# A change to a kernel

A Trainium2 kernel in raw Bass. Each change is traced through the code before it is run; then its result is given, and at the end why.

## The inputs

From the reference program:

~~~python
kernel_name = 'mk_sandwich_d1_jaxref_r4_f5bb2b'
~~~

The reference program's inputs, by name, type and shape:

~~~text
L0_attn_x: float32 [8, 512, 256]
L0_attn_Wqk_t: float32 [256, 256]
L0_attn_Wv_t: float32 [256, 256]
L0_attn_Wo_t: float32 [256, 256]
L0_attn_tau_t: float32 [16, 1, 1]
L0_attn_Wqk_c: float32 [256, 256]
L0_attn_Wv_c: float32 [256, 256]
L0_attn_Wo_c: float32 [256, 256]
L0_attn_tau_c: float32 [8, 1, 1]
L0_attn_ln1_w: float32 [256]
L0_attn_ln1_b: float32 [256]
L0_attn_ln2_w: float32 [256]
L0_attn_ln2_b: float32 [256]
L0_attn_gamma1: float32 [256]
L0_attn_gamma2: float32 [256]
L0_ffn_w_router: float32 [256, 8]
L0_ffn_w1: float32 [8, 256, 1024]
L0_ffn_b1: float32 [8, 1024]
L0_ffn_w2: float32 [8, 1024, 256]
L0_ffn_b2: float32 [8, 256]
~~~

## The kernel

This version passes the check below. Parts that the changes do not touch are left out, as marked.

~~~python
import collections
import math
import struct
from contextlib import ExitStack
import numpy as np
import concourse.bass as bass
from concourse import mybir
B, N, D = 8, 512, 256
H, DH = 16, 16
CH, CDH = 8, 32
NE, HID = 8, 1024
EPS = 1e-5
P = 128
C = N // P
KC = D // P
TOK = B * N
SUB = 256
HALVES = SUB // P
SUBTILES = (2 * TOK + NE * (SUB - 1)) // SUB
PAIRS = 2 * TOK // (2 * SUB)
SINGLES = SUBTILES - 2 * PAIRS
NUNITS = PAIRS + SINGLES
BEGUN = -(-(2 * N * (B - 2) - NE * (2 * SUB - 1)) // (2 * SUB))
# ... lines 24 to 29 left out
VE = 2 * NE
# ... lines 31 to 43 left out
CONST = {}
# ... lines 45 to 53 left out
VEC = {}
# ... lines 55 to 58 left out
    _at += _width
NVEC = _at
EARLY_AT = {8: ['norm1'], 9: ['z1']}
# ... lines 62 to 68 stand in the diff
STEPS = [name for at in (EARLY_AT, PRE_AT, POST_AT, LAST_AT) for names in at.values() for name in names] + ['tables']
TAIL_AT = {0: [('chan', B - 2)], 2: [('chan_add', B - 2), ('residual', B - 1)], 3: [('untok0', B - 1)], 5: [('untok1', B - 1)],
           6: [('chan_stats', B - 2)], 8: [('proj', B - 1)], 9: [('chan_norm', B - 2)], 10: [('z2', B - 1)],
           11: [('z3t0', B - 2)], 12: [('z3t1', B - 2)], 13: [('logits', B - 2)], 14: [('soft', B - 2), ('top', B - 2)],
           17: [('prefix', B - 2)], 18: [('x2t', B - 1)], 20: [('qkc', B - 1)], 22: [('gram', B - 1)], 24: [('dist', B - 1)],
# ... lines 74 to 80 stand in the diff
    def body(b, par, att=True, early=False, pre=False, post=False, late=None, first=False):
# ... lines 82 to 88 stand in the diff
                        do[name](of, of_par)
            if att:
                do["att_end"](b, par, pos, first)
    body(-2, 0, att=False, early=True)
    body(-1, 1, att=False, early=True, pre=True)
    body(0, 0, early=True, pre=True, first=True)
    body(1, 1, early=True, pre=True, post=True)
    with eng.Fori(0, B // 2 - 2) as lap:
        b = 2 * lap + 2
        body(b, 0, early=True, pre=True, post=True, late=LATE_AT)
# ... lines 99 to 104 left out
    do = dict.fromkeys(STEPS, lambda *_: None)
# ... lines 106 to 110 left out
def at_least(eng, sem, value):
    if not isinstance(value, int) or value > 0:
        eng.wait_ge(sem, value)
def wait_alone(eng, sem, value, spare):
    eng.wait_ge(sem, value)
    eng.sem_inc(spare, 1)
class Chain:
    def __init__(self, eng, sem, per):
        self.eng, self.sem, self.per, self.n, self.b = eng, sem, per, 0, 0
    def did(self, ins):
        ins.then_inc(self.sem, 1)
        self.n += 1
    def at(self, b):
        assert self.n in (0, self.per), (self.n, self.per)
        self.b, self.n = b, 0
    def wait(self, spare=None):
# ... lines 127 to 129 left out
def program(nc, x, weights, vecs, consts, experts1, experts2, out):
    f32, bf16, i32, u32 = mybir.dt.float32, mybir.dt.bfloat16, mybir.dt.int32, mybir.dt.uint32
    ACT, ALU, AX = mybir.ActivationFunctionType, mybir.AluOpType, mybir.AxisListType
    ds = bass.ds
# ... lines 134 to 136 left out
    rows = nc.dram_tensor("expert_rows", (NE * TOK, ROW), f32, kind="Internal").ap()
    ys = nc.dram_tensor("choice_rows", (TOK + DUMPS * P, D), f32, kind="Internal").ap()
    outer = ExitStack()
    with outer:
# ... lines 141 to 144 left out
        sb, _, sem = make(outer)
        alone = sem("alone")
        X = sb("X", [P, B * C, D], f32)
        KT = sb("KT", [P, NCONST], f32)
        COUNT = sb("COUNT", [P, C + 1, NE], f32)
        RI = sb("RI", [P, SUBTILES, HALVES], i32)
        WI = sb("WI", [P, NUNITS], i32)
        OK = sb("OK", [P, SUBTILES, HALVES], f32)
        DUMP = sb("DUMP", [P, SUBTILES, HALVES], f32)
        FE = sb("FE", [P, SUBTILES], f32)
        def const(name):
            a, w = CONST[name]
            return KT[:, a:a + w]
# ... lines 158 to 167 left out
        sb, pb, sem = make(outer)
# ... lines 169 to 177 left out
        SM2 = sb("SM2", [P, 6, C], f32)
        X1 = sb("X1", [P, C, D], f32)
# ... lines 180 to 200 left out
        HALF = sb("HALF", [P, 2, C], f32)
        TAKEN = sb("TAKEN", [P, NE], f32)
        MU = sb("MU", [P, B * C], f32)
        ST = sb("ST", [P, C, 6], f32)
        MV = sb("MV", [P, C, 2], f32)
# ... lines 206 to 208 left out
        TK, TN = Z3T, ON[:, :, :].rearrange("p (m c) e -> p m (c e)", m=KC)
# ... lines 210 to 224 left out
        VA = sb("VA", [P, 2, C, H, 32], f32)
# ... lines 226 to 237 left out
        setup_done, setup_pool, early_links = sem("setup_done"), sem("setup_pool"), sem("early_links")
        pre_links, post_links = sem("pre_links"), sem("post_links")
        z1_ready, rs_ready = sem("z1_ready"), sem("rs_ready")
        qf_ready, sq_ready, qp_ready, np_ready = sem("qf_ready"), sem("sq_ready"), sem("qp_ready"), sem("np_ready")
        pre_full, pre_free = sem("pre_full"), sem("pre_free")
# ... lines 243 to 246 left out
        q_stored, n_stored = [sem("q_stored0"), sem("q_stored1")], sem("n_stored")
        op_loaded = [sem(f"op_loaded{g}") for g in range(GROUPS)]
        s_full, e_ready, pv_done, po_read = sem("s_full"), sem("e_ready"), sem("pv_done"), sem("po_read")
# ... lines 250 to 252 left out
        mb_ready, we_ready, z3_ready, z3t_ready = sem("mb_ready"), sem("we_ready"), sem("z3_ready"), sem("z3t_ready")
        lg_ready, pr_ready, oh_ready, slot_ready = sem("lg_ready"), sem("pr_ready"), sem("oh_ready"), sem("slot_ready")
# ... lines 255 to 266 stand in the diff
        late = Chain(None, late_links, 3 * C + 15)
        def emptied(eng, b, j):
# ... lines 269 to 272 left out
        def load_keys(eng, b, g):
            a, first = operand(OPA, g), g % 2 * 4
            v = qs[g // 2].rearrange("k d h n -> (k d) h n")[:, first:first + 4]
            for at, parts in ((0, 3), (3, 2), (5, 1)):
                eng.dma_start(a[DH * at:DH * (at + parts)], v[0:DH * parts]).then_inc(op_loaded[g], 16)
            eng.wait_ge(n_stored, 16 * (b + 1))
            eng.dma_start(a[6 * DH:6 * DH + 3], ns[:, 4 * g:4 * g + 4, :]).then_inc(op_loaded[g], 16)
        def load_queries(eng, b, g):
            o, first = operand(OPB, g), g % 2 * 4
            for at, part in ((5, 2), (4, 1), (3, 1), (2, 0), (1, 0), (0, 0)):
                eng.dma_start(o[DH * at:DH * at + DH], qs[g // 2][part][:, first:first + 4]).then_inc(op_loaded[g], 16)
            eng.wait_ge(n_stored, 16 * (b + 1))
            eng.dma_start(o[6 * DH + 3:6 * DH + 6], ns[:, 4 * g:4 * g + 4, :]).then_inc(op_loaded[g], 16)
        def others_emptied(pe, b):
            if isinstance(b, int) and b + BEHIND >= B:
                pe.wait_ge(pre_free, PRE_USES * B)
            else:
                pe.wait_ge(pre_free, PRE_USES * (b + BEHIND) + 5)
# ... lines 291 to 296 left out
        def sync_program(sp):
            xv = x.rearrange("(b p c) e -> b p c e", p=P, c=C)
            sp.dma_start(X[:, 0:C, :], xv[0]).then_inc(x_loaded, 16)
# ... lines 300 to 304 left out
            for h in range(H // KC):
                q, g = h % 4, h // 4
                at = 32 * q + DH * g
# ... lines 308 to 314 stand in the diff
                    at_least(sp, op_loaded[g], LOADS * b)
                for k in range(3):
                    sp.dma_start(qs[m][k].rearrange("d h n -> h d n"), QP[:, m, k, :]).then_inc(q_stored[m], 16)
            def store_norms(b):
# ... lines 319 to 321 left out
                sp.dma_start(ns.rearrange("x h n -> h x n"), NP[:, :, :]).then_inc(n_stored, 16)
            def load(b, m):
                wait_alone(sp, q_stored[m], PARTS * (b + 1), alone)
# ... lines 325 to 329 left out
            def clear(b):
                sp.dma_start(rows.rearrange("(e b p r) f -> b p e (r f)", e=NE, b=B, p=P)[ds(b, 1)]
                             .rearrange("a p e f -> (a p) e f"),
                             ZERO[:, :].unsqueeze(1).to_broadcast([P, NE, C * ROW])).then_inc(rows_clear, 16)
            def att(b, par, pos, first):
# ... lines 335 to 338 left out
                if isinstance(b, int) and b == B - 2 and pos == 4:
                    sp.dma_start(ys.rearrange("(p n r) e -> p n (r e)", p=P, r=C),
                                 ZERO[:, 0:C * D].unsqueeze(1).to_broadcast([P, TOK // P // C + DUMPS // C, C * D])).then_inc(choices_clear, 16)
            do = {"att": att}
            def sq(b, par):
                store(b, 0)
                store_norms(b)
                if isinstance(b, int) and b == 0:
                    sp.wait_ge(q_stored[0], PARTS)
# ... lines 348 to 352 left out
        def gpsimd_program(pool):
            g = nc.gpsimd
            two_ones = struct.unpack("<f", struct.pack("<I", 0x3F803F80))[0]
            pool.sem_inc(rows_free, 1)
            g.memset(HALF[:, :, :], -0.5).then_inc(half_ready, 1)
            pool.wait_ge(half_ready, 1)
            g.memset(OPA[6 * DH:KA, :, :].bitcast(f32), two_ones).then_inc(setup_pool, 1)
            pool.wait_ge(setup_pool, 1)
            g.memset(AT[:, :, :], 0.0).then_inc(setup_pool, 1)
            g.memset(ZERO[:, :], 0.0).then_inc(setup_pool, 1)
            g.memset(COUNT[:, :, :], 0.0).then_inc(setup_pool, 1)
            def rest_of_setup():
                pool.wait_ge(z1_ready, 1)
# ... lines 366 to 372 stand in the diff
                    pool.wait_ge(qf_ready, KC * b + m + 1)
                    g.tensor_tensor(SQ[:, m, :], QF[:, m, :], QF[:, m, :], ALU.mult).then_inc(sq_ready, 1)
# ... lines 375 to 391 stand in the diff
                wait_alone(pool, slot_ready, b + 1, alone)
                for c in range(C):
# ... lines 394 to 397 left out
                pool.sem_inc(rows_free, 1)
            do["prefix"] = prefix
            def norm1(b, par):
                if isinstance(b, int) and b == 0:
                    pool.wait_ge(setup_pool, 4)
                pool.wait_ge(var1_ready, b + 1)
                g.tensor_tensor(SM[:, 3, :, :], SM[:, 0, :, :], HALF[:, 0:2, :], ALU.pow).then_inc(root1_ready, 1)
# ... lines 405 to 407 left out
            def proj(b, par):
                pool.wait_ge(var2_ready, b + 1)
                g.tensor_tensor(SM2[:, 3, :], SM2[:, 0, :], HALF[:, 0, :], ALU.pow).then_inc(root2_ready, 1)
            do["proj"] = proj
            def end_root(b, n):
                pool.wait_ge(var3_ready, 2 * b + n + 1)
                g.tensor_tensor(SM2[:, 2, :], SM2[:, 1, :], HALF[:, 0, :], ALU.pow).then_inc(root3_ready, 1)
            def chan(b, par):
                end_root(b, 0)
            do["chan"] = chan
            def chan_stats(b, par):
                end_root(b, 1)
            do["chan_stats"] = chan_stats
            return do
        def scalar_program(act):
# ... lines 423 to 428 stand in the diff
                act.wait_ge(pre_full, PRE_USES * b + j + 1)
            def takep(b, j):
# ... lines 431 to 434 left out
            def xt(k):
                def step(b, par):
                    take(b, k)
                    affine(XT[:, k, :], bank(b, k), vec("ln1_w")[:, k:k + 1], vec("ln1_b")[:, k:k + 1]).then_inc(pre_free, 1)
                return step
            do["xt0"], do["xt1"] = xt(0), xt(1)
            def qk(m):
                def step(b, par):
                    take(b, 2 + m)
                    at_least(act, sq_ready, KC * b)
                    at_least(act, qp_ready, KC * b)
                    at_least(act, q_stored[m], PARTS * b)
                    a.copy(QF[:, m, :], bank(b, 2 + m)).then_inc(qf_ready, 1)
# ... lines 448 to 459 stand in the diff
                        act.wait_ge(q_stored[0], PARTS)
                        load_keys(act, b, 0)
                return step
# ... lines 463 to 479 left out
            def z3t(k):
                def step(b, par):
# ... lines 482 to 485 left out
            def att(b, par, pos, first):
# ... lines 487 to 491 left out
                for i in range(2):
# ... lines 493 to 495 left out
                    a.activation(E[:, s % 2, h, :, :], PS[:, u % 2, :, :], ACT.Exp,
                                 scale=vec("tau_t")[:, 4 * (s // 2) + h:4 * (s // 2) + h + 1]).then_inc(e_ready, 1)
# ... lines 498 to 517 left out
            def soft(b, par):
# ... lines 519 to 522 left out
        def vector_program(dve):
            v = nc.vector
            post.eng = ends.eng = late.eng = dve
            for i in range(2):
                dve.sem_inc(post_free[i], 1)
            def scales():
                dve.wait_ge(v_loaded, 32)
                dve.wait_ge(w_rest, 16 * (1 + H // KC))
                v.tensor_scalar_mul(vec("tau_t"), vec("tau_t"), 2.0 / math.sqrt(DH))
                v.tensor_scalar_mul(vec("tau_c"), vec("tau_c"), 2.0 / math.sqrt(N))
                for k in range(KC):
                    v.tensor_tensor(mat(wo, k), mat(wo, k), vec("gamma1"), ALU.mult)
# ... lines 535 to 541 stand in the diff
                dve.wait_ge(pre_full, PRE_USES * b + j + 1)
            def takep(b, j):
                dve.wait_ge(post_full, POST_USES * b + j + 1)
# ... lines 545 to 548 left out
            def norm1(b, par):
# ... lines 550 to 555 left out
                dve.sem_inc(alone, 1)
                for c in range(C):
                    early.did(v.bn_stats(ST[:, c, :], X[:, ds(C * b + c, 1), :].rearrange("p a e -> p (a e)")))
                early.wait(alone)
                for c in range(C):
                    early.did(v.bn_aggr(MV[:, c, :], ST[:, c, :]))
# ... lines 562 to 568 stand in the diff
                r = SM[:, 3, :, :]
                dve.wait_ge(root1_ready, b + 1)
                at_least(dve, pre_full, PRE_USES * (b - 1) + 2)
# ... lines 572 to 575 left out
                v.tensor_copy(RS[:, ds(C * b, C)], r[:, 0, :]).then_inc(rs_ready, 1)
# ... lines 577 to 579 left out
            def qk(m):
                def step(b, par):
                    if m == 0:
                        pre.at(b)
                    dve.wait_ge(pre_free, PRE_USES * b + 3 + m)
# ... lines 585 to 588 left out
                    v.tensor_tensor(QP[:, m, 2, :], QR[:, m, :], QP[:, m, 1, :], ALU.subtract).then_inc(qp_ready, 1)
                return step
            do["split0"], do["split1"] = qk(0), qk(1)
            def sq(b, par):
                take(b, 4)
                v.tensor_copy(NF[:, 0, :], PA[0:H, :]).then_inc(pre_free, 1)
            do["sq"] = sq
            def parts(b, par):
                dve.wait_ge(pre_free, PRE_USES * b + 5)
# ... lines 598 to 604 left out
                v.tensor_tensor(NP[:, 2, :], NF[:, 1, :], NP[:, 1, :], ALU.subtract).then_inc(np_ready, 1)
            do["np"] = parts
            def untok(m):
                def step(b, par):
# ... lines 609 to 613 left out
                    post.wait()
                    blocks = TK[:, :, :].rearrange("p r (j e) -> p r j e", e=32)
                    post.did(v.reciprocal(REC[:, :, :], blocks[:, :, :, DH]))
                    post.wait()
# ... lines 618 to 620 left out
                    post.wait()
# ... lines 622 to 628 left out
            def post_root(b):
                dve.wait_ge(root2_ready, b + 1)
                return MV2[:, 0, :, :], SM2[:, 3, :]
            def end_root(b, n):
# ... lines 633 to 639 stand in the diff
                                    X1[:, 2 * i:2 * i + 2, :], ALU.add).then_inc(post_free[i], 1)
                emptied(dve, b, 0)
                emptied(dve, b, 1)
                post_stats(lambda c: X1[:, c, :])
# ... lines 644 to 650 left out
            def gram(b, par):
                v.tensor_copy(GS[:, :, :], takep(b, 6)[:, 0:2 * P].rearrange("p (k e) -> p k e", k=2)).then_inc(post_free[0], 1)
                emptied(dve, b, 6)
                v.tensor_tensor(DG[:, :, :], GS[:, :, :], const("ident").unsqueeze(1).to_broadcast([P, 2, P]),
                                ALU.mult).then_inc(dg_ready, 1)
            do["gram"] = gram
            def dist(b, par):
# ... lines 658 to 665 left out
                post.wait()
                for k in range(2):
                    post.did(v.tensor_scalar_mul(L[:, k, :], L[:, k, :], vec("tau_c")[:, k:k + 1]))
                post.wait()
# ... lines 670 to 685 left out
            def chan(b, par):
# ... lines 687 to 694 left out
            def chan_add(b, par):
# ... lines 696 to 701 left out
            def chan_stats(b, par):
# ... lines 703 to 705 left out
            def chan_norm(b, par):
# ... lines 707 to 714 left out
            def logits(b, par):
# ... lines 716 to 725 left out
            def top(b, par):
# ... lines 727 to 746 left out
                late.wait()
                v.tensor_tensor(OH[:, 2, :, :], OH[:, 0, :, :], OH[:, 1, :, :], ALU.add).then_inc(oh_ready, 1)
            do["top"] = top
            def prefix(b, par):
# ... lines 751 to 754 left out
                for c in range(C):
                    late.did(v.tensor_tensor(COUNT[:, c + 1, :], COUNT[:, c, :], PX[:, 1, c, :], ALU.add))
                    late.wait()
                late.did(v.tensor_tensor(RK[:, 0, :, :], COUNT[:, 0:C, :], PX[:, 0, :, :], ALU.add))
                late.wait()
# ... lines 760 to 762 left out
                late.wait()
                for k in range(2):
                    late.did(v.tensor_tensor(RK[:, 1 + k, :, :], RK[:, 0, :, :], OH[:, k, :, :], ALU.mult))
                late.wait()
                late.did(v.reduce_sum(SF[:, :, :], RK[:, 1:3, :, :], AX.X))
                late.wait()
                v.tensor_copy(SLOT[:, :, :], SF[:, :, :]).then_inc(slot_ready, 1)
            do["prefix"] = prefix
            def begin(b, par):
# ... lines 772 to 778 stand in the diff
            do["tables"] = rest
            return do
        def tensor_program(pe):
# ... lines 782 to 842 left out
            def xt(k):
                def step(b, par):
# ... lines 845 to 851 left out
            def qk(m):
                def step(b, par):
# ... lines 854 to 868 left out
            def vv(i):
                def step(b, par):
# ... lines 871 to 943 left out
            def chan(b, par):
# ... lines 945 to 947 left out
            def z3t(k):
                def step(b, par):
# ... lines 950 to 956 left out
            def logits(b, par):
# ... lines 958 to 965 left out
            def prefix(b, par):
# ... lines 967 to 969 left out
                t.matmul(ps[:, 0:C * NE], const("lower"), sel, start=True, stop=True)
                t.matmul(ps[:, C * NE:2 * C * NE], const("ones"), sel, start=True, stop=True).then_inc(late_full, 1)
            do["prefix"] = prefix
# ... lines 973 to 979 stand in the diff
            inner = ExitStack()
            y_sent, y_rows, experts = stage2(nc, make(inner), tables, tables_ready, const, rows, ys, experts1, experts2, begun, PB, X, out)
            inner.close()
            last = stage3(nc, make(apart), X, HALF[:, :, :].rearrange("p a c -> p (a c)"), ys, out, y_sent, y_rows, x_kept)
# ... lines 984 to 1016 left out
def blocks_of(t):
    return 2 * HALVES if t < PAIRS else HALVES
def first_block(t):
    return sum(blocks_of(u) for u in range(t))
def groups_of(t):
    return HID // P if t < PAIRS else HID // P // 2
def first_group(t):
    return sum(groups_of(u) for u in range(t))
# ... lines 1025 to 1027 left out
def fill_begun(nc, dve, table_links, begun_ready, COUNT, const, free, TAKEN, tables):
    v, ALU, AX = nc.vector, mybir.AluOpType, mybir.AxisListType
    RI, WI, OK, DUMP, FE = tables
    U, at = BEGUN, [0]
    def take(*shape):
        n = math.prod(shape)
        at[0] += n
        flat = free[:, at[0] - n:at[0]]
        return flat if len(shape) == 1 else flat.rearrange("p (a b) -> p a b", a=shape[0])
    linked = [0]
    def link(i):
        linked[0] += 1
        i.then_inc(table_links, 1)
        dve.wait_ge(table_links, linked[0])
# ... lines 1042 to 1055 left out
    unit = const("unit")[:, 0:2 * U].rearrange("p (u two) -> p u two", two=2)[:, :, 0]
# ... lines 1057 to 1063 left out
    wide = [P, U, 2 * HALVES]
    link(v.tensor_tensor(RI[:, 0:2 * U, :].rearrange("p (u two) i -> p u (two i)", two=2), place.unsqueeze(2).to_broadcast(wide),
                         const("lanes").unsqueeze(1).to_broadcast(wide), ALU.add))
    link(v.tensor_copy(FE[:, 0:2 * U].rearrange("p (u two) -> p u two", two=2)[:, :, 0], expert))
    link(v.tensor_scalar(WI[:, 0:U], expert, float(P), const("lane"), ALU.mult, ALU.add))
    link(v.memset(OK[:, 0:2 * U, :], 1.0))
# ... lines 1070 to 1076 stand in the diff
    def take(*shape):
        n = math.prod(shape)
        at[0] += n
        flat = free[:, at[0] - n:at[0]]
        if len(shape) == 1:
            return flat
        if len(shape) == 2:
            return flat.rearrange("p (a b) -> p a b", a=shape[0])
        return flat.rearrange("p (a b c) -> p a b c", a=shape[0], b=shape[1])
    linked = [LINKS_BEGUN]
    def link(i):
# ... lines 1088 to 1093 stand in the diff
                                2.0 * SUB, const("regions").rearrange("p (k e) -> p k e", k=2), ALU.mult, ALU.add))
    over, count, kinds = take(NE, STEPS_E), take(NE), take(VE)
    pairs, odd = kinds[:, 0:NE], kinds[:, NE:VE]
    link(v.tensor_tensor(over, more.unsqueeze(2).to_broadcast([P, NE, STEPS_E]),
# ... lines 1098 to 1103 left out
    link(v.tensor_tensor(cube, kinds.unsqueeze(1).to_broadcast([P, VE, VE]),
                         const("before").rearrange("p (v u) -> p v u", v=VE), ALU.mult))
    link(v.reduce_sum(start, cube, AX.X))
    used, whole, from_pair = take(1), start[:, NE:NE + 1], take(1)
    link(v.tensor_tensor(used, start[:, VE - 1:VE], kinds[:, VE - 1:VE], ALU.add))
# ... lines 1109 to 1135 stand in the diff
    link(v.tensor_tensor(held, reached.unsqueeze(2).to_broadcast([P, S, VE]),
                         start.unsqueeze(1).to_broadcast([P, S, VE]), ALU.is_ge))
    for i in range(3):
        yield
# ... lines 1140 to 1142 left out
    first, limit, expert, row = chosen[:, 0, :], chosen[:, 1, :], chosen[:, 2, :], take(S, HALVES)
    wide = [P, S, HALVES]
    link(v.scalar_tensor_tensor(offset, unit, 2.0 * SUB, offset, ALU.mult, ALU.add))
    link(v.tensor_tensor(first, first, offset, ALU.add))
# ... lines 1147 to 1163 stand in the diff
    f32, f32r, i32 = mybir.dt.float32, mybir.dt.float32r, mybir.dt.int32
    ACT, ALU = mybir.ActivationFunctionType, mybir.AluOpType
    IND = bass.IndirectOffsetOnAxis
    RI, WI, OK, DUMP, FE = tables
    sb, pb, sem = made
    HC = HID // P
    PIECES = 4
    PIECE = KC * HID // PIECES
    PIECE_ORDER = (0, 2, 1, 3)
# ... lines 1173 to 1179 stand in the diff
    NT = sb("NT", [P, 3, TB], f32)
    DI = sb("DI", [P, 3, TB], i32)
# ... lines 1182 to 1200 left out
    y_region, y_half, y_ready = sem("y_region"), sem("y_half"), sem("y_ready")
    NOTES = 4
    def turn_blocks(t):
        return sum(blocks_of(u) for u in range(t % 2, t + 1, 2))
# ... lines 1205 to 1224 left out
    def sync(sp):
# ... lines 1226 to 1229 left out
        sp.wait_ge(begun["n_stored"], 16 * B)
        for t in range(NUNITS):
            if t == BEGUN:
                sp.wait_ge(tables_ready, 1)
            row = nc.sync.value_load(WI[0:1, t:t + 1], min_val=0, max_val=(NE - 1) * P)
# ... lines 1235 to 1237 left out
            sp.dma_start(WG1[:, :], experts1[bass.ds(row, P), :]).then_inc(w1_loaded, 16)
            if t == 0:
                sp.wait_ge(begun["s_full"], UNITS * B)
                sp.wait_ge(begun["rows_clear"], 16 * B)
# ... lines 1242 to 1244 left out
            sp.dma_start(WG2[:, :], experts2[bass.ds(row, P), :]).then_inc(w2_loaded, 16)
            if BEGUN <= t < BEGUN + KEPT:
                b = t - BEGUN
                sp.wait_ge(begun["x1_added"], b + 1)
                sp.dma_start(out[b * N:(b + 1) * N].rearrange("(p c) e -> p c e", c=C), X[:, C * b:C * b + C, :]).then_inc(begun["x_kept"], 16)
    def gpsimd(pool, do):
        g = nc.gpsimd
        at_slot = tail(do)
        def gather_rows(t):
            if t == 0:
                pool.wait_ge(begun["begun_ready"], 1)
                pool.wait_ge(begun["pre_full"], PRE_USES * B)
                for m in range(KC):
                    pool.wait_ge(begun["q_stored"][m], PARTS * B)
                pool.wait_ge(begun["n_stored"], 16 * B)
# ... lines 1260 to 1266 stand in the diff
            for i in range(blocks_of(t)):
                b = first_block(t) + i
                g.indirect_dma_start(out=XG[:, t % 2, i, :], out_offset=None, in_=rows,
# ... lines 1270 to 1281 stand in the diff
            n = blocks_of(t)
            pool.wait_ge(g_ready, t + 1)
            pool.wait_ge(w2_loaded, 16 * (t + 1))
            if t == 0:
                pool.wait_ge(begun["pv_done"], SETS * B)
            if t >= 2:
                pool.wait_ge(y_ready, first_block(t - 1))
            g.tensor_tensor(BW[:, t % 2, 0:n, :], WG2[:, HC * D:].unsqueeze(1).to_broadcast([P, n, D]),
                            G[:, t % 2, 0:n].unsqueeze(2).to_broadcast([P, n, D]), ALU.mult).then_inc(b2_ready, 1)
# ... lines 1291 to 1317 left out
    def scalar(act, do):
# ... lines 1319 to 1325 left out
        def bias(t):
# ... lines 1327 to 1350 left out
        def unit0(*_):
            for m in range(KC):
                act.wait_ge(begun["q_stored"][m], PARTS * B)
            act.wait_ge(begun["n_stored"], 16 * B)
# ... lines 1355 to 1380 left out
    def vector(dve, do):
        v = nc.vector
# ... lines 1383 to 1390 stand in the diff
            total, rest = PY[:, i, :], BW[:, t % 2, i, :]
            if joined(t):
                total, rest = sums(i)[:, 0, :], Y[:, t % 2, i, :]
                v.scalar_tensor_tensor(rest, sums(i)[:, 1, :], G[:, t % 2, i:i + 1], BW[:, t % 2, i, :], ALU.mult, ALU.add
                                       ).then_inc(y_half, 1)
                dve.wait_ge(y_half, first_block(t) - first_block(BEGUN) + i + 1)
            v.scalar_tensor_tensor(Y[:, t % 2, i, :], total, G[:, t % 2, i:i + 1], rest, ALU.mult, ALU.add
                                   ).then_inc(y_ready, 1)
        def note(t):
            n, r, s = blocks_of(t), t % 2, subtile_of(t)
            w0, w1, e0, token = (XG[:, r, 0:n, D + i] for i in range(4))
            valid, dump = (x[:, s:s + n // HALVES, :].rearrange("p s i -> p (s i)") for x in (OK, DUMP))
# ... lines 1403 to 1466 left out
    def tensor(pe, do):
# ... lines 1468 to 1470 left out
        def first(t, j):
# ... lines 1472 to 1479 left out
            for c in range(n * j, n * j + n):
                at = c % n * w
# ... lines 1482 to 1487 left out
        def turn(t, k):
            if k == 0:
                pe.wait_ge(x_gathered[t % 2], 16 * turn_blocks(t))
            at_least(pe, x_lo, KC * t + k)
# ... lines 1492 to 1502 stand in the diff
                pe.wait_ge(h_lo, first_group(t) + j + 1)
            if c % 2 == 0:
# ... lines 1505 to 1511 stand in the diff
                    last = m.matmul(sums(i)[:, 0, :], HP[:, 1, at:at + P], W2P[:, c, 0, :], start=False, stop=(c == HC - 1),
                                    skip_group_check=True)
                    continue
                for a, o in terms:
# ... lines 1516 to 1522 stand in the diff
            pe.wait_ge(begun["late_free"], LATE_USES * (B - 2))
            turn(0, 0)
        do["unit0"] = unit0
        do["unit1"] = lambda *_: turn(0, 1)
        def units():
            for t in range(NUNITS):
                for j in range(groups_of(t)):
                    first(t, j)
# ... lines 1531 to 1536 stand in the diff
                        turn(t + 1, 1)
                    at_slot(first_slot(t) + groups_of(t) + c)
# ... lines 1539 to 1541 left out
def stage3(nc, made, X, half, ys, out, y_sent, y_rows, x_kept):
    f32 = mybir.dt.float32
    ACT, ALU = mybir.ActivationFunctionType, mybir.AluOpType
    CHUNKS = [(b, 0, C) for b in range(B - 1)] + [(B - 1, c, C // 2) for c in (0, C // 2)]
    BY_STORE = KEPT
    LAG = 2
    sb, pb, sem = made
# ... lines 1549 to 1551 left out
    MV = sb("MVF", [P, B, C, 2], f32)
    R = sb("RF", [P, 4, B, C], f32)
# ... lines 1554 to 1571 left out
    def gpsimd(pool):
        g = nc.gpsimd
        pool.wait_ge(x_kept, 16 * BY_STORE)
        for i, (b, c, n) in enumerate(CHUNKS):
            var, nmean, r, bias = (R[:, q, b, c:c + n] for q in range(4))
# ... lines 1577 to 1580 left out
            if 1 <= i <= BY_STORE:
                of, at, rows = CHUNKS[i - 1]
                pool.wait_ge(normed, done(i))
                g.dma_start(ov[of][:, at:at + rows, :], T[:, of, at:at + rows, :], accum_op=ALU.add).then_inc(out_added, 16)
    def vector(dve):
        v = nc.vector
        at = [0]
        def link(i):
            at[0] += 1
            i.then_inc(links, 1)
# ... lines 1591 to 1609 left out
    def scalar(act):
        for i, (b, c, n) in enumerate(CHUNKS):
            act.wait_ge(scaled, i + 1)
            for a in range(c, c + n):
                nc.scalar.activation(T[:, b, a, :], YC[:, b, a, :], ACT.Identity, scale=R[:, 2, b, a:a + 1],
                                     bias=R[:, 3, b, a:a + 1]).then_inc(normed, 1)
    return Experts(sync, gpsimd, scalar, vector, None)
def constants():
    a = np.zeros((P, NCONST), np.float32)
    def put(name, value):
        at, w = CONST[name]
# ... lines 1621 to 1630 left out
    put("steps", np.tile(np.arange(STEPS_E) * SUB, NE))
# ... lines 1632 to 1642 left out
def kernel(**inputs):
# ... lines 1644 to 1653 left out
    for name, value in [("gamma1", g["gamma1"]), ("gamma2", g["gamma2"]), ("tau_t", g["tau_t"].reshape(-1)),
# ... lines 1655 to 1658 left out
        at, w = VEC[name]
# ... lines 1660 to 1676 left out
~~~

## The check

Each version is built for the chip and then run in the instruction-level simulator with its race detector on. The run must end, and the outputs must be finite and agree with the reference within bounds. A version can fail by a data race, a semaphore race, a deadlock, NaN or inf, wrong values, a read of memory that it has not written, or a refusal by the build. The simulator fills memory that was never written with NaN and refuses most reads of bytes that still belong to an earlier tile. The race detector takes semaphore waits and drains, with what follows from them, as order. Queue order serves between TensorE's matmuls and transposes, except in the row-tile case below; on another engine it does not order a compute instruction's write after an earlier compute instruction's read, whatever the distance. It also counts as data races, when nothing orders them, two engines on one PSUM bank and 32-partition quadrant, reads included; two matmuls from different row tiles of one tiling mode into one bank and quadrant; and two Pool instructions in which different Q7 cores both read or both write the same 16 partitions, the cores being counted from each operand's start partition. A wait on an engine's compute instruction covers its earlier compute instructions. Most reads of SBUF or PSUM bytes last written under another tensor's name are refused, padding included.

## Change 1, to the kernel above

~~~diff
--- before.py
+++ after.py
@@ -62,7 +62,8 @@
 PRE_AT = {0: ['xt0'], 1: ['xt1'], 2: ['qk0'], 3: ['qk1'], 4: ['split0'], 6: ['sq', 'np'], 7: ['split1'], 14: ['v0'], 15: ['v1']}
 POST_AT = {1: ['untok0'], 2: ['residual', 'untok1'], 5: ['proj'], 6: ['z2'], 8: ['x2t'], 9: ['qkc'], 10: ['gram'],
            11: ['dist'], 12: ['soft_c'], 13: ['weights_c'], 14: ['mix'], 15: ['weff']}
-LATE_AT = {0: ['chan'], 1: ['chan_add'], 4: ['chan_stats'], 5: ['chan_norm'], 7: ['z3t0'], 8: ['z3t1'], 9: ['logits'], 10: ['soft'],
+FIRST_AT = {5: ['chan_norm']}
+LATE_AT = {0: ['chan'], 1: ['chan_add'], 4: ['chan_stats'], 7: ['z3t0'], 8: ['z3t1'], 9: ['logits'], 10: ['soft'],
            11: ['top'], 13: ['prefix']}
 LAST_AT = {0: ['chan'], 1: ['chan_add'], 2: ['chan_stats'], 3: ['chan_norm'], 4: ['z3t0'], 5: ['z3t1'], 6: ['logits'], 7: ['soft', 'top'],
            9: ['prefix', 'begin']}
@@ -74,7 +75,7 @@
            25: [('soft_c', B - 1)], 27: [('weights_c', B - 1)], 29: [('mix', B - 1)], 31: [('weff', B - 1)], 33: [('chan', B - 1)],
            36: [('chan_add', B - 1)], 37: [('chan_stats', B - 1)], 39: [('chan_norm', B - 1)], 42: [('z3t0', B - 1)],
            43: [('z3t1', B - 1)], 44: [('logits', B - 1)], 45: [('soft', B - 1)], 46: [('top', B - 1)], 50: [('prefix', B - 1)],
-           **{k: [('tables', B - 1)] * n for k, n in {52: 1, 53: 1, 54: 1, 55: 1, 57: 1, 58: 1, 59: 1, 60: 1, 62: 2, 63: 2}.items()}}
+           **{k: [('tables', B - 1)] * n for k, n in {26: 1, 52: 1, 53: 1, 54: 1, 55: 1, 57: 1, 58: 1, 59: 1, 60: 1, 62: 1, 66: 1}.items()}}
 def schedule(eng, own):
     do = dict.fromkeys(STEPS + ["att", "att_end", "unit0", "drain0", "unit1", "drain1"], lambda *_: None)
     do.update(own)
@@ -82,7 +83,7 @@
         for pos in range(2 * SETS):
             if att:
                 do["att"](b, par, pos, first)
-            for flag, at, of, of_par in ((post, POST_AT, b - 1, 1 - par), (late, late, b - 2, par), (early, EARLY_AT, b + 2, par),
+            for flag, at, of, of_par in ((late is LATE_AT, FIRST_AT, b - 2, par), (post, POST_AT, b - 1, 1 - par), (late, late, b - 2, par), (early, EARLY_AT, b + 2, par),
                                          (pre, PRE_AT, b + 1, 1 - par)):
                 if flag:
                     for name in at.get(pos, []):
@@ -255,12 +256,12 @@
         table_links = sem("table_links")
         rows_clear, x1_ready, x1_links, choices_clear = sem("rows_clear"), sem("x1_ready"), sem("x1_links"), sem("choices_clear")
         x_kept = sem("x_kept")
-        half_ready = sem("half_ready")
+        half_ready, ones_ready = sem("half_ready"), sem("ones_ready")
         sent, rows_free, x1_added = sem("sent"), sem("rows_free"), sem("x1_added")
         var1_ready, root1_ready = sem("var1_ready"), sem("root1_ready")
         var2_ready, root2_ready = sem("var2_ready"), sem("root2_ready")
         var3_ready, root3_ready = sem("var3_ready"), sem("root3_ready")
-        begun_ready, tables_ready = sem("begun_ready"), sem("tables_ready")
+        begun_ready, rows_known, tables_ready = sem("begun_ready"), sem("rows_known"), sem("tables_ready")
         w_rest = sem("w_rest")
         post = Chain(None, post_links, STATS + 2 * 5 + 9)
         ends = Chain(None, end_links, 2 * STATS + C)
@@ -308,7 +309,7 @@
                 sp.dma_start(WB[at:at + DH, 0, :, :], wview[DH * h:DH * h + DH, 2]).then_inc(w_rest, 16)
             for b in range(1, B):
                 sp.dma_start(X[:, C * b:C * b + C, :], xv[b]).then_inc(x_rest, 16)
-            sp.wait_ge(setup_pool, 6)
+            sp.wait_ge(setup_pool, 5)
             def store(b, m):
                 wait_alone(sp, qp_ready, KC * b + m + 1, alone)
                 for g in (2 * m, 2 * m + 1):
@@ -366,7 +367,6 @@
                 pool.wait_ge(setup_pool, 4)
                 g.memset(OPB[6 * DH:KA, :, :].bitcast(f32), two_ones).then_inc(setup_pool, 1)
                 pool.wait_ge(setup_pool, 5)
-                g.memset(VA[:, :, :, :, :], 1.0).then_inc(setup_pool, 1)
             do = {}
             def qk(m):
                 def step(b, par):
@@ -375,17 +375,13 @@
                 return step
             do["qk0"], do["qk1"] = qk(0), qk(1)
             def residual(b, par):
-                at_least(pool, x1_added, b)
                 mus, rss = SM2[:, 4, :], SM2[:, 5, :]
                 pool.wait_ge(rs_ready, b + 1)
+                at_least(pool, x1_ready, 4 * b)
                 g.tensor_copy(mus, MU[:, ds(C * b, C)]).then_inc(x1_links, 1)
                 g.tensor_copy(rss, RS[:, ds(C * b, C)]).then_inc(x1_links, 1)
-                pool.wait_ge(x1_links, 2 * b + 2)
-                g.tensor_tensor(X1[:, :, :], X[:, ds(C * b, C), :], mus.unsqueeze(2).to_broadcast([P, C, D]), ALU.subtract
-                                ).then_inc(x1_ready, 1)
-                pool.wait_ge(x1_ready, 2 * b + 1)
-                g.tensor_tensor(X1[:, :, :], X1[:, :, :], rss.unsqueeze(2).to_broadcast([P, C, D]), ALU.mult
-                                ).then_inc(x1_ready, 1)
+                pool.wait_ge(x1_links, 3 * b + 2)
+                g.tensor_tensor(mus, mus, rss, ALU.mult).then_inc(x1_links, 1)
             do["residual"] = residual
             def prefix(b, par):
                 pool.wait_ge(rows_clear, 16 * (b + 1))
@@ -423,6 +419,9 @@
             a = nc.scalar
             act.wait_ge(half_ready, 1)
             a.activation(WARM[:, :], HALF[:, 0, :], ACT.Exp)
+            for half in range(2):
+                a.activation(VA[:, half, :, :, :].rearrange("p c h d -> p (c h d)"), HALF[:, 0, 0:1].to_broadcast([P, C * H * 32]),
+                             ACT.Copy, scale=-2.0).then_inc(ones_ready, 1)
             act.wait_ge(v_loaded, 32)
             do = {}
             def take(b, j):
@@ -448,12 +447,19 @@
                     a.copy(QP[:, m, 0, :], bank(b, 2 + m)).then_inc(pre_free, 1)
                 return step
             do["qk0"], do["qk1"] = qk(0), qk(1)
+            def residual(b, par):
+                at_least(act, x1_added, b)
+                act.wait_ge(x1_links, 3 * b + 3)
+                for c in range(C):
+                    a.activation(X1[:, c, :], X[:, ds(C * b + c, 1), :].rearrange("p a e -> p (a e)"), ACT.Identity,
+                                 scale=SM2[:, 5, c:c + 1], bias=SM2[:, 4, c:c + 1]).then_inc(x1_ready, 1)
+            do["residual"] = residual
             def vv(i):
                 def step(b, par):
                     take(b, 5 + i)
                     at_least(act, pv_done, SETS * (b - 1))
                     if isinstance(b, int) and b == 0:
-                        act.wait_ge(setup_pool, 6)
+                        act.wait_ge(ones_ready, 2)
                     a.copy(VA[:, par, 2 * i:2 * i + 2, :, 0:DH],
                            PA[:, :].rearrange("p (c h d) -> p c h d", c=2, h=H)).then_inc(pre_free, 1)
                     if isinstance(b, int) and b == 0 and i == 1:
@@ -535,7 +541,7 @@
                     last = v.tensor_tensor(mat(woc, k), mat(woc, k), vec("gamma2"), ALU.mult)
                 last.then_inc(setup_done, 1)
                 dve.wait_ge(setup_done, 1)
-                dve.wait_ge(setup_pool, 6)
+                dve.wait_ge(setup_pool, 5)
             early = Chain(dve, early_links, 2 * C + 2)
             pre = Chain(dve, pre_links, 2 * KC + 3)
             def take(b, j):
@@ -562,7 +568,7 @@
                 early.wait()
                 early.did(v.tensor_scalar_add(var[:, 0, :], MV[:, :, 1], EPS))
                 v.tensor_scalar(var[:, 1, :], MV[:, :, 1], 1.0 + EPS, EPS * EPS, ALU.mult, ALU.add).then_inc(var1_ready, 1)
-                early.did(v.tensor_copy(MU[:, ds(C * b, C)], MV[:, :, 0]))
+                early.did(v.tensor_scalar_mul(MU[:, ds(C * b, C)], MV[:, :, 0], -1.0))
                 early.wait()
             do["norm1"] = norm1
             def z1(b, par):
@@ -633,7 +639,7 @@
                 dve.wait_ge(root3_ready, 2 * b + n + 1)
                 return MV2[:, 1, :, :], SM2[:, 2, :]
             def proj(b, par):
-                dve.wait_ge(x1_ready, 2 * (b + 1))
+                dve.wait_ge(x1_ready, 4 * (b + 1))
                 dve.sem_inc(alone, 1)
                 for i in range(2):
                     v.tensor_tensor(X1[:, 2 * i:2 * i + 2, :], takep(b, i).rearrange("p (c e) -> p c e", c=2),
@@ -772,7 +778,7 @@
                 if isinstance(b, int) and b == B - 3:
                     fill_begun(nc, dve, table_links, begun_ready, COUNT, const, QR[:, :, :].rearrange("p k n -> p (k n)"), TAKEN, tables)
             do["begin"] = begin
-            sections = fill_tables(nc, dve, table_links, tables_ready, COUNT, TAKEN, const,
+            sections = fill_tables(nc, dve, table_links, rows_known, tables_ready, COUNT, TAKEN, const,
                                    OT[:, :, :].rearrange("p g n -> p (g n)"), tables)
             def rest(b, par):
                 next(sections, None)
@@ -973,7 +979,7 @@
             return do
         tables = (RI, WI, OK, DUMP, FE)
         mix.close()
-        begun = dict(begun_ready=begun_ready, pre_full=pre_full, pre_free=pre_free, q_stored=q_stored, n_stored=n_stored, s_full=s_full,
+        begun = dict(begun_ready=begun_ready, rows_known=rows_known, pre_full=pre_full, pre_free=pre_free, q_stored=q_stored, n_stored=n_stored, s_full=s_full,
                      rows_clear=rows_clear, choices_clear=choices_clear, x1_added=x1_added, x_kept=x_kept, pv_done=pv_done, po_read=po_read, late_free=late_free)
         apart = ExitStack()
         with apart:
@@ -1070,7 +1076,7 @@
     link(v.memset(DUMP[:, 0:2 * U, :], 0.0))
     assert linked[0] == LINKS_BEGUN
     dve.sem_inc(begun_ready, 1)
-def fill_tables(nc, dve, table_links, tables_ready, COUNT, TAKEN, const, free, tables):
+def fill_tables(nc, dve, table_links, rows_known, tables_ready, COUNT, TAKEN, const, free, tables):
     v, ALU, AX = nc.vector, mybir.AluOpType, mybir.AxisListType
     RI, WI, OK, DUMP, FE = (x[:, (2 if i != 1 else 1) * BEGUN:] for i, x in enumerate(tables))
     S, at = LEFT, [0]
@@ -1088,6 +1094,12 @@
         linked[0] += 1
         i.then_inc(table_links, 1)
         dve.wait_ge(table_links, linked[0])
+    unit, offset, bounds, steps = take(S), take(S), take(2, VE + 1), take(3, VE)
+    link(v.tensor_copy(unit, const("unit")))
+    link(v.tensor_copy(offset, const("offset")))
+    link(v.memset(bounds, 0.0))
+    link(v.tensor_copy(steps[:, 2, :], const("expert_steps")))
+    yield
     rows_of, more, base = COUNT[:, 0, :], take(NE), take(VE)
     link(v.scalar_tensor_tensor(more, TAKEN[:, :], -2.0 * SUB, rows_of, ALU.mult, ALU.add))
     link(v.scalar_tensor_tensor(base.rearrange("p (k e) -> p k e", k=2), TAKEN[:, :].unsqueeze(1).to_broadcast([P, 2, NE]),
@@ -1109,27 +1121,21 @@
     link(v.tensor_scalar(used, used, -1.0, None, ALU.add))
     link(v.tensor_scalar(from_pair, whole, float(LEFT_PAIRS), None, ALU.max))
     yield
-    unit, offset, split, step = take(S), take(S), take(SINGLES), take(SINGLES)
+    split, step = take(SINGLES), take(SINGLES)
     halfway, number, pair_of = (const("single")[:, k * SINGLES:(k + 1) * SINGLES] for k in range(3))
-    link(v.tensor_copy(unit, const("unit")))
-    link(v.tensor_copy(offset, const("offset")))
     link(v.tensor_scalar(split, halfway, whole, None, ALU.is_lt))
     link(v.tensor_tensor(offset[:, 2 * LEFT_PAIRS:], offset[:, 2 * LEFT_PAIRS:], split, ALU.mult))
-    yield
     link(v.tensor_scalar(unit[:, 2 * LEFT_PAIRS:], number, from_pair, None, ALU.subtract))
     link(v.tensor_tensor(step, pair_of, unit[:, 2 * LEFT_PAIRS:], ALU.subtract))
     link(v.tensor_tensor(step, step, split, ALU.mult))
     link(v.tensor_tensor(unit[:, 2 * LEFT_PAIRS:], unit[:, 2 * LEFT_PAIRS:], step, ALU.add))
     yield
-    bounds, steps = take(2, VE + 1), take(3, VE)
-    link(v.memset(bounds, 0.0))
     link(v.scalar_tensor_tensor(bounds[:, 0, 1:], start, -2.0 * SUB, base, ALU.mult, ALU.add))
     link(v.scalar_tensor_tensor(bounds[:, 0, NE + 1:], pairs, 2.0 * SUB, bounds[:, 0, NE + 1:], ALU.mult, ALU.add))
     link(v.tensor_tensor(bounds[:, 1, 1:].rearrange("p (k e) -> p k e", k=2),
                          const("regions").rearrange("p (k e) -> p k e", k=2),
                          rows_of.unsqueeze(1).to_broadcast([P, 2, NE]), ALU.add))
     link(v.tensor_tensor(steps[:, 0:2, :], bounds[:, :, 1:], bounds[:, :, 0:VE], ALU.subtract))
-    link(v.tensor_copy(steps[:, 2, :], const("expert_steps")))
     yield
     reached, held, picked, chosen = take(S), take(S, VE), take(S, VE), take(3, S)
     link(v.tensor_scalar(reached, unit, used, None, ALU.min))
@@ -1147,17 +1153,17 @@
     link(v.tensor_tensor(row, first.unsqueeze(2).to_broadcast(wide),
                          const("lanes")[:, 0:HALVES].unsqueeze(1).to_broadcast(wide), ALU.add))
     link(v.tensor_tensor(OK[:, :, :], row, limit.unsqueeze(2).to_broadcast(wide), ALU.is_lt))
-    yield
-    link(v.tensor_tensor(DUMP[:, :, :], row, limit.unsqueeze(2).to_broadcast(wide), ALU.is_ge))
-    link(v.tensor_tensor(DUMP[:, :, :], DUMP[:, :, :], const("dump")[:, 2 * BEGUN * HALVES:].rearrange("p (s i) -> p s i", s=S), ALU.mult))
     link(v.tensor_scalar(limit, limit, -1.0, None, ALU.add))
     link(v.tensor_tensor(row, row, limit.unsqueeze(2).to_broadcast(wide), ALU.min))
     link(v.tensor_copy(RI[:, :, :], row))
+    dve.sem_inc(rows_known, 1)
     yield
     link(v.tensor_copy(FE[:, :], expert))
     link(v.tensor_scalar(expert, expert, float(P), const("lane"), ALU.mult, ALU.add))
     link(v.tensor_copy(WI[:, 0:LEFT_PAIRS], expert[:, 0:2 * LEFT_PAIRS].rearrange("p (u two) -> p u two", two=2)[:, :, 0]))
     link(v.tensor_copy(WI[:, LEFT_PAIRS:], expert[:, 2 * LEFT_PAIRS:]))
+    link(v.scalar_tensor_tensor(DUMP[:, :, :], OK[:, :, :], 0.0, const("dump")[:, 2 * BEGUN * HALVES:].rearrange("p (s i) -> p s i", s=S),
+                                ALU.is_equal, ALU.mult))
     dve.sem_inc(tables_ready, 1)
 Experts = collections.namedtuple("Experts", "sync gpsimd scalar vector tensor")
 def stage2(nc, made, tables, tables_ready, const, rows, ys, experts1, experts2, begun, PB, X, out):
@@ -1173,7 +1179,7 @@
     BANKS = 3
     WIDE = 2 * SUB
     TB = 2 * HALVES
-    REST_AT = max(TAIL_AT)
+    REST_AT = 63
     assert KC * HID == HC * D and len(PIECE_ORDER) == PIECES and 2 * PIECES == HC
     B1 = sb("B1", [P, HC], f32)
     G = sb("G", [P, 2, TB], f32)
@@ -1260,7 +1266,7 @@
             if t == 1:
                 pool.wait_ge(begun["rows_clear"], 16 * B)
             if t == BEGUN:
-                pool.wait_ge(tables_ready, 1)
+                pool.wait_ge(begun["rows_known"], 1)
             if t >= 2:
                 pool.wait_ge(xt_full, KC * (t - 1))
                 pool.wait_ge(g_ready, t - 1)
@@ -1270,12 +1276,15 @@
                                      in_offset=IND(ap=RI[:, b // HALVES, b % HALVES:b % HALVES + 1], axis=0)
                                      ).then_inc(x_gathered[t % 2], 16)
         def send(t):
-            pool.wait_ge(y_ready, first_block(t + 1))
             if t == 0:
                 pool.wait_ge(begun["choices_clear"], 16)
             else:
                 pool.wait_ge(y_sent[(t - 1) % 2], 16 * turn_blocks(t - 1))
             for i in range(blocks_of(t)):
+                if t == NUNITS - 1:
+                    pool.wait_ge(y_ready, first_block(t) + i + 1)
+                elif i == 0:
+                    pool.wait_ge(y_ready, first_block(t + 1))
                 g.indirect_dma_start(out=ys, out_offset=IND(ap=DI[:, t % 3, i:i + 1], axis=0),
                                      in_=Y[:, t % 2, i, :], in_offset=None, compute_op=ALU.add).then_inc(y_sent[t % 2], 16)
         def weigh_bias(t):
@@ -1383,8 +1392,11 @@
         at_slot = tail(do)
         notes = Chain(dve, note_links, NOTES)
         def result(t, i):
+            if t == NUNITS - 1:
+                dve.wait_ge(y_region, first_group(t + 1) - blocks_of(t) + 1 + i)
             if i == 0:
-                dve.wait_ge(y_region, first_group(t + 1))
+                if t < NUNITS - 1:
+                    dve.wait_ge(y_region, first_group(t + 1))
                 dve.wait_ge(b2_ready, t + 1)
                 if t >= 2:
                     dve.wait_ge(y_sent[t % 2], 16 * turn_blocks(t - 2))
@@ -1492,11 +1504,12 @@
             for i in range(blocks_of(t)):
                 last = m.transpose(PT[:, i * P:i * P + P], XG[:, t % 2, i, k * P:k * P + P], const("ident"))
             last.then_inc(xt_full, 1)
-        def second(t, c):
+        def second(t, c, blocks=None):
             n, w = chunks_per_group(t), width(t)
+            blocks = range(blocks_of(t)) if blocks is None else blocks
             j = c // n
             if c == 0 and t >= 1:
-                pe.wait_ge(y_ready, first_block(t))
+                pe.wait_ge(y_ready, first_block(t - 1) + min(blocks_of(t - 1), blocks_of(t)))
             if c == 0 and t == 0:
                 pe.wait_ge(begun["po_read"], GROUPS * B)
             if c % n == 0:
@@ -1505,7 +1518,7 @@
                 pe.wait_ge(w2_lo, PIECES * t + c // 2 + 1)
             if c == 0 and t == BEGUN:
                 pe.wait_ge(begun["late_free"], LATE_USES * B)
-            for i in range(blocks_of(t)):
+            for i in blocks:
                 at = j * WIDE + c % n * w + i * P
                 if joined(t):
                     m.matmul(sums(i), HP[:, 0, at:at + P], W2P[:, c, :, :], start=(c == 0), stop=(c == HC - 1), skip_group_check=True)
@@ -1516,7 +1529,7 @@
                     last = m.matmul(PY[:, i, :], HP[:, a, at:at + P], W2P[:, c, o, :],
                                     start=(c == 0 and (a, o) == terms[0] and i % 2 == 0),
                                     stop=(c == HC - 1 and (a, o) == terms[-1]), skip_group_check=True)
-            if c % n == n - 1:
+            if c % n == n - 1 if len(blocks) == blocks_of(t) else c == HC - 1:
                 last.then_inc(y_region, 1)
         def unit0(*_):
             pe.wait_ge(begun["pre_free"], PRE_USES * B)
@@ -1531,6 +1544,13 @@
                     at_slot(first_slot(t) + j)
                 if t + 1 < NUNITS:
                     turn(t + 1, 0)
+                if t == NUNITS - 1:
+                    for c in range(HC // 2):
+                        second(t, c)
+                    for i in range(blocks_of(t)):
+                        for c in range(HC // 2, HC):
+                            second(t, c, [i])
+                    break
                 for c in range(HC):
                     second(t, c)
                     if c == 3 and t + 1 < NUNITS:
~~~

### Trace

1. Inventory, in diff order.
 - `chan_norm` leaves `LATE_AT` for `FIRST_AT`, so it comes ahead of the POST steps at pos 5.
 - `TAIL_AT` `tables` calls change, with new slots 26 and 66.
 - New semaphores are `ones_ready` and `rows_known`. `setup_pool` waits go 6 to 5.
 - The VA fill moves from Pool to ScalarE.
 - `residual` is split: Pool computes SM2 rows 4 and 5, ScalarE writes X1. `x1_links` takes 3 per batch, `x1_ready` 4. MU is stored negated.
 - `fill_tables` gets an early section, a later DUMP and `rows_known`. `REST_AT = 63`.
 - The Pool gather at `t == BEGUN` waits `rows_known`.
 - `send`, `result`, `second` and `units` split the last unit by block. The PE wait on `y_ready` is loosened.

2. Constants. PAIRS = 8192/512 = 16, SUBTILES = 10232//256 = 39, SINGLES = 7, NUNITS = 23. BEGUN = ceil((6144-4088)/512) = 5. A pair has 8 groups, 4 blocks and 16 slots; a single has 4 groups and 2 blocks.

3. Setup count. Increments are OPA 1, AT, ZERO and COUNT to 4, OPB 5. The changed waits ask 5, which is reachable. Is a 6 left somewhere hidden? No printed line has one.

4. VA fill. `HALF[:, 0, 0:1].to_broadcast([P, C * H * 32])` gives 2048 elements, and each VA half is 4·16·32 = 2048 contiguous ones. -0.5 · -2.0 = 1.0. ScalarE reads HALF after `half_ready`. Does the later `a.copy(VA[..., 0:DH])` race with the fill? At b = 0 `act.wait_ge(ones_ready, 2)` stands before it, and both halves have incremented. PE reads after that copy's `pre_free`, which covers the earlier fills. Copy is a ScalarE function in every table set by the Trainium skill's page "ScalarE: Activation LUTs", and `scale` is an immediate there.

5. `residual` algebra. MU = -mean; SM2 row 4 = -mean·rs, row 5 = rs. `ACT.Identity` gives rs·X - mean·rs, the old value up to rounding. Would another reader of MU see a flipped sign? Among printed lines only Pool's `mus` copy reads it; the hidden part of z1 is not shown.

6. `residual` semaphores.
 - b = 0: Pool copies raise `x1_links` to 2; `wait_ge(x1_links, 2)`; the product makes 3; ScalarE waits 3 and raises `x1_ready` to 4; DVE proj waits 4.
 - b = 3: Pool waits `x1_ready` 12, so the reads of SM2 for b = 2 are over; links go 9, 11, 12; ScalarE waits 12; DVE waits 16.
 - b = 7: 28, then links 21 to 24, DVE 32.
 All meet. Pool's consecutive write and read of SM2 have the wait between them.

7. Removed waits. Pool drops `at_least(pool, x1_added, b)`; it guarded X1, and ScalarE, now the writer, has it. X reaches ScalarE through `rs_ready`, Pool and `x1_links`; the DVE statistics had to have the loaded X first. The later DVE proj waits `x1_ready`, so later writes of X follow the reads.

8. Can ScalarE now deadlock? In body b at pos 2 it waits for `x1_added` of batch b-2. The incrementing line is hidden; by name it would be `chan_add`, at pos 1. Pool already stood on this wait at pos 2, ahead of its pos-4 `chan_stats` root, so it cannot come from `chan_norm`. In the tail the list at slot 2 puts `chan_add` B-2 before `residual` B-1. ScalarE's own att and xt work for pos 0 to 2 is issued before it blocks. No cycle appears in printed lines.

9. `chan_norm` first at pos 5. It needs Pool's `chan_stats` root from pos 4, which precedes Pool's `proj`. It uses MV2 row 1 and SM2 row 2; `proj` ends with MV2 row 0 and SM2 row 3. `late is LATE_AT` is true only for bodies that carried the name in LATE_AT before; LAST_AT keeps its own. `ends` and `post` are separate chains. The destination's aliases are in hidden lines.

10. `tables` calls. Old total: 8 + 2 + 2 = 12. New: 11. Yields: one added at the front, two removed (after offset, after OK), so one section fewer. Counts agree. Section one at slot 26 writes `unit`, `offset`, `bounds`, `steps` in OT. OT as attention output would be consumed by untok at slots 3 and 5, before 26, and DVE is past those takes; any other use of OT between 26 and 52 is not printed. `bounds` zeroing precedes its partial writes, each link followed by a wait.

11. Values. OK = row < limit is made before `limit` is reduced. DUMP = (OK == 0)·dump equals (row >= limit)·dump. `expert` is untouched until WI. `rows_known` follows the link wait of the RI copy, so the increment means RI has landed. Pool needs only RI at the gather; SP still waits `tables_ready` for WI. DI comes from DVE.

12. Slot 66 lies in unit 4 (64 to 79), group 2. SP cannot load unit 5's weights before it. Would DVE wait for those weights, or run `note(5)`, before slot 66? PE's `turn(5, 0)` is at slot 72 and `first(5, 0)` at 80, so such work naturally falls later; the DVE loop is left out. `REST_AT` stays at its old numeric value, one past slot 62, the section with `rows_known`.

13. Last unit, t = 22, F = `first_group(23)`. With n = 2, full calls c = 0 to 3 increment at c = 1 and 3: F-2. Block 0, c = 4 to 7, increments at c = 7: F-1. Block 1: F. DVE waits F-2+1+0 = F-1, then F. Does DVE's read of `sums(0)` meet PE writing `sums(1)` in one bank? A joined sum is 2·256 fp32 = 2048 bytes, a full bank by the Trainium skill's PSUM page, so the banks differ. The start flag falls only on c = 0, once per bank. The `break` skips slots without entries.

14. PE wait at c = 0. Pair after pair: `first_block(t-1)+4`, unchanged. t = 16: `first_block(15)+2`; blocks 0 and 1 are read, and the single writes only those while DVE reads 2 and 3. Single after single: unchanged.

15. `send(22)` waits `first_block(22)+1` then +2 before each scatter of Y; `y_ready` is raised by DVE in that order, and DI was written earlier on DVE. Other t waits the old value at i = 0.

16. Weighing. No printed line yields a fault. The riskiest new access is ScalarE's write of X1, closed by `at_least(act, x1_added, b)` with DVE's `wait_ge(x1_ready, 4 * (b + 1))`. Remaining doubt lies in OT at slot 26, slot 66 against DVE's unit-4 work, and ScalarE's new blocking. The forecast is a pass.

Verdict before the run: it passes the check (chance of passing: 77 in 100).

### Result

The version passed the check.

## Why change 1 passed

A near version failed with a data race:

~~~text
RaceCondition: Serialization hazard (Pool instruction with Q7 core 0 writing SBUF partitions 96-111 then Pool instruction with Q7 core 6 writing SBUF partitions 96-111): the earlier instruction is Pool instruction #12 and engine Pool is only synchronized with Pool instructions through #11 when the current instruction issues; two Q7 cores both reading, or both writing, the same 16 SBUF partitions at the same time can corrupt data and hang the Pool engine (seen on trn2 hardware). Make the Pool engine wait for the earlier instruction's completion before it issues the current one.
Earlier instruction:
[cut]
~~~

From that version to this one:

~~~diff
--- before.py
+++ after.py
@@ -367,4 +367,5 @@
                 pool.wait_ge(setup_pool, 4)
                 g.memset(OPB[6 * DH:KA, :, :].bitcast(f32), two_ones).then_inc(setup_pool, 1)
+                pool.wait_ge(setup_pool, 5)
             do = {}
             def qk(m):
~~~

Removing `g.memset(VA[:, :, :, :, :], 1.0)` leaves the wait above it, `pool.wait_ge(setup_pool, 5)`, looking spent, since nothing in the setup follows it. It still has work to do. `g.memset(OPB[6 * DH:KA, :, :].bitcast(f32), two_ones)` starts at partition 6·16 = 96. The Q7 cores are counted from the operand's start, so core 0 writes partitions 96-111. The next Pool compute instruction with an output starting at partition 0 uses core 6 for those same partitions. The wait stays, and the OPB memset is the increment that brings `setup_pool` to 5, so the memset has completed before Pool issues anything later.

The near version differs only by that wait. Its message reports core 0 writing 96-111, then core 6 writing 96-111, with Pool synchronized only through #11 when #12 matters. Instruction #12 is likely the OPB memset. The cut message does not name the later one, which is likely a step's full-height `tensor_tensor`. The waits for 5 on SP and DVE order those engines and do not hold Pool.

The rule comes from the message and the stated check. The GPSIMD page supports its core: consecutive Pool instructions are no barrier between cores.

On a chip. No chip run of this version is shown, and a pass in the simulator leaves that open.

The trace in hindsight. The forecast was right, but the place where the near version breaks was not examined. Step 3 counted `setup_pool` to 5 and asked only whether the waits are reachable. It did not look at what follows the OPB memset on Pool once the VA memset is gone, nor at the start partition 96. Step 6 applied the Pool ordering rule to SM2 only. Steps 4, 6, 7, 13 and 14 close the other main accesses, mostly with printed lines. Steps 5, 8, 9, 10 and 12 rested partly on left-out lines: readers of MU, the `x1_added` increment, aliases, uses of OT, and the DVE unit loop. The pass settles those doubts for the simulator only.

To carry over. When a Pool instruction is removed from behind a semaphore wait, check whether the wait still separates the earlier Pool instruction from the next one that remains, counting Q7 cores from each operand's start partition.
